# A change to a kernel

A Trainium2 kernel in raw Bass for eight cores. Each change is traced through the code before it is run; then its result is given, and at the end why.

## The inputs

The reference program's inputs, by name, type and shape, before any split over the cores:

~~~text
x: float32 [8, 112, 1024]
ctx_4096: float32 [8, 375, 1024]
L0_attn_W_in: float32 [4096, 1024]
L0_attn_conv_w: float32 [2048, 4]
L0_attn_conv_b: float32 [2048]
L0_attn_W_x: float32 [96, 2048]
L0_attn_W_dt: float32 [2048, 64]
L0_attn_b_dt: float32 [2048]
L0_attn_A_log: float32 [2048, 16]
L0_attn_D: float32 [2048]
L0_attn_W_out: float32 [1024, 2048]
L0_ffn_router_weight: float32 [64, 1024]
L0_ffn_router_bias: float32 [64]
L0_ffn_expert_bias: float32 [64, 1024]
~~~

## The kernel

This version passes the check below. Parts that the changes do not touch are left out, as marked.

~~~python
import concourse.bass as bass
from concourse import mybir
from contextlib import ExitStack
F32 = mybir.dt.float32
ALU = mybir.AluOpType
ACT = mybir.ActivationFunctionType
AX = mybir.AxisListType
NCORES = 8
L, H = 112, 1024
DI, NS, R, KC = 2048, 16, 64, 4
SK, E = 375, 64
P = 128
NI, NK = DI // P, H // P
HALF = H // 2
SSM = R + 2 * NS
SC = SK // 3
LN_EPS, RMS_EPS = 1e-5, 1e-6
LOG_EXP = "natural_log_exp_and_others"
GT = 4
NG = NI // GT
ST = 2
NU = 4
SUBS = NI // ST
UPS = NS // NU
UNITS = SUBS * UPS
# ... lines 26 to 56 stand in the diff
def decoder_layer(nc, x, ctx, ctx_t, w_in, w_out, w_x, w_dt, consts, means, w_router, b_router, e_bias, out):
    bc_rows = nc.dram_tensor("bc_rows", (2, NS * L), F32, kind="Internal").ap()
# ... lines 59 to 66 stand in the diff
        xn = sb("xn", [L, H])
        xnT = sb("xnT", [P, NK, L])
        xs = sb("xs", [P, NI, L])
        xd = sb("xd", [P, NI, L])
        wr = sb("wr", [P, SLOTS, NK * P])
        wx = sb("wx", [P, NI, SSM])
        wdt = sb("wdt", [R + 1, DI])
        cst = sb("cst", [P, NCONST])
        a_neg = sb("a_neg", [P, NI, NS])
        mean_w = sb("mean_w", [SSM, SSM])
        ident = sb("ident", [P, P])
        ssm = sb("ssm", [SSM, L])
        ssm_sq = sb("ssm_sq", [SSM, L])
        ssm_rs = sb("ssm_rs", [SSM, 2, L])
        ts = sb("ts", [R + 1, L])
        bc = sb("bc", [SSM, L])
        bc_all = sb("bc_all", [P, 2, NS, L])
# ... lines 84 to 95 stand in the diff
        rb = sb("rb", [P, E])
        eb = sb("eb", [E, H])
        ones = sb("ones", [P, 1])
        kmean = sb("kmean", [SC, 3])
        kmean_all = sb("kmean_all", [P, SK])
        logit = sb("logit", [L, E])
        eps = sb("eps", [P, 2])
        stats = sb("stats", [L, 3, 28])
        e_s = sb("e_s", [L, SK])
        eT = sb("eT", [SC, 3, L])
        sm = sb("sm", [L, 16])
        e_r = sb("e_r", [L, E])
        rest = sb("rest", [L, E])
        w_r = sb("w_r", [L, E])
        rT = sb("rT", [E, L])
        res = sb("res", [L, H])
        def const(name):
            at, n = CONST[name]
            return cst[:, at:at + n]
# ... lines 115 to 132 stand in the diff
        kT_in, kv_in, rw_in, eb_in = sem("kT_in"), sem("kv_in"), sem("rw_in"), sem("eb_in")
        w_used = sem("w_used")
        setup = sem("setup")
        ones_ready = sem("ones_ready")
        decay_zero = sem("decay_zero")
        stat = sem("stat")
        mv_ready, lv_ready, rs_ready, xn_ready = sem("mv_ready"), sem("lv_ready"), sem("rs_ready"), sem("xn_ready")
        xT_full = sem("xT_full")
# ... lines 141 to 153 stand in the diff
        out_done = sem("out_done")
        x1_ready, s_full, max_ready, e_ready, rec_ready = (sem(n) for n in ("x1_ready", "s_full", "max_ready", "e_ready", "rec_ready"))
        eT_full, eT_ready, pv_full, x2_ready = (sem(n) for n in ("eT_full", "eT_ready", "pv_full", "x2_ready"))
        l_full, rmax_ready, er_ready, top = (sem(n) for n in ("l_full", "rmax_ready", "er_ready", "top"))
        wr_ready, wT_full, wT_ready, wsum_ready = (sem(n) for n in ("wr_ready", "wT_full", "wT_ready", "wsum_ready"))
        kmean_ready, kmean_full, kmean_copied = sem("kmean_ready"), sem("kmean_full"), sem("kmean_copied")
        kT_centred, wsum_full, rw_centred = sem("kT_centred"), sem("wsum_full"), sem("rw_centred")
        last_hc, l_ready, esum_ready = sem("last_hc"), sem("l_ready"), sem("esum_ready")
# ... lines 162 to 169 stand in the diff
            return t[:, k * HALF:(k + 1) * HALF]
        def quarter(t, k):
            return t[:, k * QUARTER:(k + 1) * QUARTER]
        block = stack.enter_context(nc.Block())
        @block.sync
        def _(sp):
            def load_tile(n):
                kind, t = USES[n]
                src = {"x": w_in[t], "gate": w_in[(NI + t) % (2 * NI)], "out": w_out[t % NI]}[kind]
                if n >= SLOTS:
# ... lines 180 to 206 stand in the diff
            sp.dma_start(quarter(out, 3), quarter(res, 3)).then_inc(stored, 16)
            sp.wait_ge(stored, 48)
        @block.gpsimd
        def _(pool):
            pool.memset(ident[:, :], 0.0).then_inc(setup, 1)
            pool.memset(eps[:, 0:1], LN_EPS)
            pool.memset(eps[:, 1:2], RMS_EPS).then_inc(setup, 1)
# ... lines 214 to 220 stand in the diff
                d = dsk[:, tiles].unsqueeze(2).to_broadcast([P, GT, L])
                pool.tensor_tensor(xd[:, tiles, :], xs[:, tiles, :], d, ALU.mult).then_inc(xd_ready, 1)
            pool.wait_ge(const_in, 16)
            for g in range(NG):
                skip(g)
            pool.wait_ge(xd_ready, NG)
            for q in range(UNITS - 1):
                n0 = NU * (q % UPS)
                if q == 0:
                    pool.wait_ge(bc_copied, 2)
                elif q < UPS:
                    pool.wait_ge(bc_in[q - 1], 16)
                pool.wait_ge(scan_done, q + 1)
# ... lines 234 to 243 stand in the diff
                pool.tensor_tensor(kT[:, k, :], kT[:, k, :], kmean_all[:, :], ALU.add).then_inc(kT_centred, 1)
        @block.scalar
        def _(act):
            def norm_scale(k):
                act.wait_ge(mv_ready, k + 1)
                act.activation(stats[:, k, LOGV:LOGV + 1], stats[:, k, VAR:VAR + 1], ACT.Ln, bias=eps[0:L, 0:1]).then_inc(lv_ready, 1)
                act.wait_ge(lv_ready, k + 1)
                act.activation(stats[:, k, RSTD:RSTD + 1], stats[:, k, LOGV:LOGV + 1], ACT.Exp, scale=-0.5).then_inc(rs_ready, 1)
# ... lines 252 to 265 left out
            def silu(i):
                act.wait_ge(conv_step, (KC - 1) * (i + 1))
                act.activation(xs[:, i, :], xs[:, i, :], ACT.Silu).then_inc(x_silu, 1)
            for i in range(NI):
                act.wait_ge(w_used, USE[("x", i)] + 1)
                act.activation(xs[:, i, :], XB[i % 4][:, 0:L], ACT.Identity, bias=cb[:, i:i + 1],
                               scale=cw[:, i, KC - 1:KC]).then_inc(conv_started, 1)
                if i:
                    silu(i - 1)
# ... lines 275 to 283 stand in the diff
            def soft_exp(p):
                act.wait_ge(z_abs, p + 1)
                act.activation(soft[:, 1, 0:dt_columns(p)], soft[:, 0, 0:dt_columns(p)], ACT.Exp, scale=-1.0).then_inc(z_exp, 1)
            def soft_log(p):
                act.wait_ge(z_exp, p + 1)
# ... lines 289 to 294 stand in the diff
            def gate_log(g):
                act.wait_ge(g_exp, g + 1)
                act.activation(gate[:, 1, :], gate[:, 0, :], ACT.Ln, bias=1.0).then_inc(g_log, 1)
            def gate_sigmoid(g):
                act.wait_ge(g_log, g + 1)
                if g:
                    act.wait_ge(sg_ready, g)
# ... lines 302 to 320 stand in the diff
            def y_rows(s):
# ... lines 322 to 358 stand in the diff
                if c:
                    act.wait_ge(kmean_ready, c)
# ... lines 361 to 380 stand in the diff
            act.dma_start(quarter(out, 2), quarter(res, 2)).then_inc(stored, 16)
        @block.tensor
        def _(pe):
            def turn(o, i, start=True, stop=True):
                k = i.shape[0]
                return pe.matmul(o, lhsT=i, rhs=ident[0:k, 0:k], start=start, stop=stop, is_transpose=True)
            def rows_turn(k, src, ready, p):
                pe.wait_ge(ready, p + 1)
                a, b = PIECES[k][p]
                for j in range(a, b):
                    last = turn(XNT[k][p][:, (j - a) * L:(j - a + 1) * L], src[:, j * P:(j + 1) * P])
# ... lines 392 to 396 left out
            def project(what, o, ks=range(NK)):
                w = weights(what) if ks[0] == 0 else wr[:, USE[what] % SLOTS, :]
                for k in ks:
                    last = pe.matmul(o, lhsT=w[:, k * P:(k + 1) * P], rhs=xnT[:, k, :], start=(k == 0), stop=(k == NK - 1))
                if ks[-1] == NK - 1:
                    last.then_inc(w_used, 1)
            def x_tile(i, ks=range(NK)):
                if i >= 4 and ks[0] == 0:
                    pe.wait_ge(conv_step, (KC - 1) * (i - 3))
# ... lines 406 to 472 stand in the diff
                if t < NI - ST and k == 1:
                    last.then_inc(w_used, 1)
            def router_sums():
                pe.wait_ge(rw_in, 32)
                for k in range(NK):
                    last = pe.matmul(OUT[1][:, 0:E], lhsT=ones[:, :].to_broadcast([P, P]), rhs=rw[:, k, :],
# ... lines 479 to 495 stand in the diff
                pe.wait_ge(xT_ready, p + 1)
                x_tile(0, range(a, b))
            for i in range(1, NI):
                x_tile(i)
# ... lines 500 to 505 left out
            gate_tile(0, range(0, 5))
            for i in range(NI - 3, NI):
                ssm_tile(i)
            gate_tile(0, range(5, 8))
# ... lines 510 to 547 stand in the diff
            rows_turn(1, rows, x1_ready, 0)
            out_tile(NI - 1, [1])
            for p, (a, b) in enumerate(PIECES[1]):
# ... lines 551 to 557 stand in the diff
            router_sums()
            for c in range(3):
                pe.wait_ge(e_ready, min(c, 1) + 1)
                turn(ET[c][0:SC, 0:L], e_s[:, c * SC:(c + 1) * SC]).then_inc(eT_full, 1)
            for p, (at, n) in enumerate(((0, HALF), (HALF, QUARTER), (HALF + QUARTER, QUARTER))):
                for c in range(3):
# ... lines 564 to 566 left out
                    last = pe.matmul(PV[p][0:L, 0:n], lhsT=eT[:, c, :], rhs=kv[:, c, at:at + n],
                                     start=(c == 0), stop=(c == 2))
                last.then_inc(pv_full, 1)
            pe.wait_ge(rw_centred, 1)
            rows_turn(2, rows, x2_ready, 1)
            for p, (a, b) in enumerate(PIECES[2]):
                pe.wait_ge(xT_ready, BEFORE[2] + p + 1)
# ... lines 574 to 584 stand in the diff
                pe.matmul(MIX[p][0:L, 0:QUARTER], lhsT=rT[:, :], rhs=quarter(eb, p),
                          start=True, stop=True).then_inc(mix_full, 1)
        @block.vector
        def _(dve):
            def moments(k, p, columns):
                dve.bn_stats(stats[:, k, 6 * p:6 * p + 6], columns).then_inc(stat, 1)
            def norm_stats(k, pieces, total):
                dve.wait_ge(stat, total)
                dve.bn_aggr(stats[:, k, MEAN:VAR + 1], stats[:, k, 0:6 * pieces]).then_inc(mv_ready, 1)
# ... lines 594 to 600 left out
            for p in range(4):
                dve.tensor_scalar(quarter(xn, p), quarter(rows, p), stats[:, 0, MEAN:MEAN + 1], stats[:, 0, RSTD:RSTD + 1],
                                  ALU.subtract, ALU.mult).then_inc(xn_ready, 1)
            dve.wait_ge(a_exp, 1)
            dve.tensor_scalar(a_neg[:, :, :], a_neg[:, :, :], -1.0, None, ALU.mult).then_inc(a_ready, 1)
            dve.wait_ge(const_in, 16)
            for i in range(NI):
                dve.wait_ge(conv_started, i + 1)
                for back in range(1, KC):
                    if back > 1:
                        dve.wait_ge(conv_step, (KC - 1) * i + back - 1)
# ... lines 612 to 650 stand in the diff
                    dve.wait_ge(bc_in[q - 1], 16)
                if q >= DRIVES:
# ... lines 653 to 659 stand in the diff
                dve.wait_ge(decay_ready, q + 1)
                dve.wait_ge(drive_done, q + 1)
# ... lines 662 to 677 stand in the diff
                if q == UNITS - 1:
                    dve.wait_ge(scan_done, UNITS)
# ... lines 680 to 693 stand in the diff
                dve.tensor_tensor(half(rows, part), half(rows, part), OUT[part][0:L, :], ALU.add).then_inc(x1_ready, 1)
                dve.wait_ge(x1_ready, part + 1)
# ... lines 696 to 702 stand in the diff
            for c in range(3):
                dve.wait_ge(eT_full, c + 1)
                dve.tensor_copy(eT[:, c, :], ET[c][0:SC, 0:L]).then_inc(eT_ready, 1)
            dve.wait_ge(e_ready, 2)
            dve.tensor_tensor(sm[:, 1:2], sm[:, 10:11], sm[:, 11:12], ALU.add).then_inc(esum_ready, 1)
            dve.wait_ge(esum_ready, 1)
            dve.reciprocal(sm[:, 2:3], sm[:, 1:2]).then_inc(rec_ready, 1)
            dve.wait_ge(wsum_full, 1)
            dve.scalar_tensor_tensor(rw[:, :, :], OUT[1][:, 0:E].unsqueeze(1).to_broadcast([P, NK, E]), -1.0 / H, rw[:, :, :],
                                     ALU.mult, ALU.add).then_inc(rw_centred, 1)
            dve.wait_ge(rec_ready, 1)
            for p, (at, n) in enumerate(((0, HALF), (HALF, QUARTER), (HALF + QUARTER, QUARTER))):
                dve.wait_ge(pv_full, p + 1)
                dve.scalar_tensor_tensor(rows[:, at:at + n], PV[p][0:L, 0:n], sm[:, 2:3],
                                         rows[:, at:at + n], ALU.mult, ALU.add).then_inc(x2_ready, 1)
                dve.wait_ge(x2_ready, p + 1)
                for m in range(at // QUARTER, (at + n) // QUARTER):
                    moments(2, m, quarter(rows, m))
# ... lines 721 to 727 stand in the diff
            dve.wait_ge(top, 2)
            dve.tensor_scalar(sm[:, 3:4], sm[:, 8:9], -1.0, None, ALU.mult).then_inc(rmax_ready, 1)
            dve.match_replace(rest[:, :], sm[:, 8:16], logit[:, :], TAKEN).then_inc(top, 1)
            dve.wait_ge(top, 3)
            dve.wait_ge(er_ready, 1)
            dve.scalar_tensor_tensor(w_r[:, :], rest[:, :], TAKEN, e_r[:, :], ALU.is_equal, ALU.mult).then_inc(wr_ready, 1)
            dve.reciprocal(sm[:, 5:6], sm[:, 4:5]).then_inc(top, 1)
            dve.wait_ge(wr_ready, 1)
            dve.reduce_sum(sm[:, 7:8], w_r[:, :], AX.X).then_inc(wsum_ready, 1)
# ... lines 737 to 749 left out
def kernel(**inputs):
# ... lines 751 to 770 left out
    ctx_t = a["ctx_4096"].reshape(NCORES, SK, NK, P).transpose(0, 3, 2, 1)
# ... lines 772 to 775 left out
    args = [nc.dram_tensor(k, in_maps[0][k].shape, F32, kind="ExternalInput").ap() for k in order]
    args.append(nc.dram_tensor("out", (L, H), F32, kind="ExternalOutput").ap())
# ... lines 778 to 780 left out
~~~

## The check

Each version is built for the chip and then run in the instruction-level simulator with its race detector on. The run must end, and the outputs must be finite and agree with the reference within bounds. A version can fail by a data race, a semaphore race, a deadlock, NaN or inf, wrong values, a read of memory that it has not written, or a refusal by the build. The simulator fills memory that was never written with NaN and refuses most reads of bytes that still belong to an earlier tile.

## Change 1, to the kernel above

~~~diff
--- before.py
+++ after.py
@@ -26,31 +26,30 @@
 UPG = UNITS // NG
 W = GT * L
 LAG = 2
-DECAYS, DRIVES, STATES = 3, 3, 4
+DECAYS, DRIVES, STATES = 2, 3, 4
 SLOTS = 11
-GATE_AT = list(range(2 * GT)) + [11, 15, 19, 20]
-OUT_AT = [UPS * s + 8 + i for s in range(SUBS - 2) for i in range(ST)]
-JOBS = {}
-for _t, _u in enumerate(GATE_AT):
-    JOBS.setdefault(_u, []).append(("gate", GT + _t))
-for _t, _u in enumerate(OUT_AT):
-    JOBS.setdefault(_u, []).append(("out", _t))
-JOBS[UNITS] = [("out", t) for t in range(NI - 2 * ST, NI)]
-USES = [("x", t) for t in range(NI)] + [("gate", t) for t in range(GT)] + [j for u in sorted(JOBS) for j in JOBS[u]]
+USES = [("x", t) for t in range(NI)] + [("gate", t) for t in range(NI)] + [("out", t) for t in range(NI)]
 USE = {what: n for n, what in enumerate(USES)}
-AHEAD = NI + 2 * GT
+CONTEXT_AT = 2 * NI
 SSM_FROM = 6
 PIECES = [[(0, 2), (2, 4), (4, 6), (6, 8)], [(0, 4), (4, 8)], [(0, 4), (4, 6), (6, 8)]]
 BEFORE = [sum(len(p) for p in PIECES[:k]) for k in range(len(PIECES))]
 QUARTER = H // 4
 MEAN, VAR, LOGV, RSTD = range(24, 28)
-XD_POOL = [1, 2, 3, 4]
 TAKEN = -3.4028234663852886e38
 WARM = 5
-GATE_ACT = {1: 0, 5: 1, 9: 2, 21: 3}
-GATE_DVE = {3: 0, 7: 1, 11: 2, 23: 3}
-DT_PE, DT_ACT, DT_DVE = 2, 3, 5
-DT_PARTS = [(0, ST), (ST, GT)] + [(GT * g, GT * (g + 1)) for g in range(1, NG)]
+DT_PARTS = [(0, 2), (2, 4), (4, 8), (12, 16), (8, 12)]
+EARLY = 3
+GATE_TILES = {2: [4], 3: [5], 4: [6], 5: [7], 7: [8], 8: [9], 9: [10, 11], 11: [12], 12: [13], 13: [14], 14: [15]}
+DT_PE = {0: 1, 4: 2, 8: 3, 12: 4}
+OUT_TILES = {17 + t: t for t in range(NI - 2)}
+SOFT_ACT = {0: 1, 4: 2, 8: 3, 12: 4}
+LOG_ACT = {0: 1, 5: 2, 9: 3, 13: 4}
+COPY_ACT = {2: 1, 6: 2, 10: 3, 14: 4}
+STEP_DVE = {1: 1, 6: 2, 10: 3, 14: 4}
+DRIVE_DVE = {1: 1, 7: 2, 10: 3, 15: 4}
+GATE_ACT = {2: 0, 6: 1, 10: 2, 15: 3}
+GATE_DVE = {3: 0, 8: 1, 11: 2, 16: 3}
 CONST = {"conv_w": (0, NI * KC), "conv_b": (NI * KC, NI), "a_log": (NI * (KC + 1), NI * NS),
          "d_skip": (NI * (KC + 1 + NS), NI)}
 NCONST = NI * (KC + 2 + NS)
@@ -59,8 +58,8 @@
     with ExitStack() as stack:
         def sb(name, shape):
             return stack.enter_context(nc.sbuf_tensor(name, shape, F32))
-        def bank(name):
-            return stack.enter_context(nc.psum_tensor(name, [P, 512], F32))
+        def bank(name, banks=1):
+            return stack.enter_context(nc.psum_tensor(name, [P, 512 * banks], F32))
         def sem(name):
             return stack.enter_context(nc.semaphore(name))
         rows = sb("rows", [L, H])
@@ -84,12 +83,12 @@
         soft = sb("soft", [P, 3, W])
         gate = sb("gate", [P, 3, W])
         sg = sb("sg", [P, NI, L])
-        u = sb("u", [P, 2, GT, L])
-        decay = sb("decay", [P, DECAYS, NU, ST, L])
+        dt = sb("dt", [P, NI, L])
+        u_last = sb("u_last", [P, W])
         drv = sb("drv", [P, DRIVES, NU, ST, L])
         h = sb("h", [P, STATES, NU, ST, L])
         y_t = sb("y_t", [L, 2, ST * P])
-        v = sb("v", [P, 2, ST, L])
+        v = sb("v", [P, NI, L])
         kT = sb("kT", [P, NK, SK])
         kv = sb("kv", [SC, 3, H])
         rw = sb("rw", [P, NK, E])
@@ -115,18 +114,22 @@
         cw = const("conv_w").rearrange("p (i k) -> p i k", i=NI)
         cb = const("conv_b")
         dsk = const("d_skip")
-        Z = [bank("z0"), bank("z1")]
-        GB = bank("gate_bank")
-        Y = [bank("y0"), bank("y1")]
-        YT = bank("y_turned")
-        OUT = [bank("out0"), bank("out1")]
-        XB = [GB, OUT[1], YT, Y[1]]
-        XNT = [(Z[0], Z[1], OUT[0], Y[0]), (GB, YT), (GB, YT, Y[0])]
-        ET = (Z[0], GB, YT)
-        PV = (Y[0], Y[1], OUT[0])
-        MIX = (OUT[0], OUT[1], GB, YT)
-        DT_BANK = (Z[0], YT, Z[1], Z[0], Z[1])
-        GATE_BANK = [OUT[0], OUT[1], GB, GB]
+        D = [bank("decay0", 2), bank("decay1", 2)]
+        U, YB = bank("u"), bank("y")
+        M = [bank("shared0"), bank("shared1")]
+        DA, DB = [d[:, 0:512] for d in D], [d[:, 512:1024] for d in D]
+        decay = [d[:, 0:NU * ST * L].rearrange("p (n i t) -> p n i t", n=NU, i=ST) for d in D]
+        u = U[:, 0:W].rearrange("p (j t) -> p j t", j=GT)
+        Y, YT = YB[0:L, 0:ST * P], YB[:, ST * P:ST * (P + L)]
+        OUT = M
+        XB = [DA[0], DB[0], DA[1], DB[1]]
+        XNT = [(M[0], M[1], U, YB), (DA[1], DB[1]), (DA[1], DB[1], YB)]
+        KMEAN, SCORE, TURNED = DA[0], DB[0], DA[0]
+        ET = (DA[0], DA[1], DB[1])
+        PV = (YB, U, M[0])
+        MIX = (M[0], M[1], DA[1], DB[1])
+        DT_BANK = (M[0], M[0], M[1], M[0], M[1])
+        GATE_BANK = (M[1], M[0], M[1], M[0])
         x_in = [sem("x_in0"), sem("x_in1")]
         const_in, wx_in, wdt_in, mean_in = sem("const_in"), sem("wx_in"), sem("wdt_in"), sem("mean_in")
         w_in_sem = [sem(f"w_in{s}") for s in range(SLOTS)]
@@ -141,13 +144,13 @@
         xT_ready = sem("xT_ready")
         a_exp, a_ready = sem("a_exp"), sem("a_ready")
         conv_started, conv_step, x_silu = sem("conv_started"), sem("conv_step"), sem("x_silu")
-        xd_ready, xd_added = sem("xd_ready"), sem("xd_added")
+        xd_ready = sem("xd_ready")
         ssm_full, ssm_copied, sq_ready, mean_full = sem("ssm_full"), sem("ssm_copied"), sem("sq_ready"), sem("mean_full")
         ms_log, ms_rs, ts_ready, bc_ready = sem("ms_log"), sem("ms_rs"), sem("ts_ready"), sem("bc_ready")
         bc_full, bc_copied, bc_stored = sem("bc_full"), sem("bc_copied"), sem("bc_stored")
         bc_in = [sem(f"bc_in{c}") for c in range(1, UPS)]
         z_full, z_abs, z_exp, z_log = sem("z_full"), sem("z_abs"), sem("z_exp"), sem("z_log")
-        dt_ready, u_ready = sem("dt_ready"), sem("u_ready")
+        dt_ready, dt_copied, u_ready, u_moved = sem("dt_ready"), sem("dt_copied"), sem("u_ready"), sem("u_moved")
         g_exp, g_log, g_sig, sg_ready = sem("g_exp"), sem("g_log"), sem("g_sig"), sem("sg_ready")
         decay_ready, drive_done, scan_done, hc_done = sem("decay_ready"), sem("drive_done"), sem("scan_done"), sem("hc_done")
         summed, y_out, y_turned, v_ready = sem("summed"), sem("y_out"), sem("y_turned"), sem("v_ready")
@@ -162,8 +165,9 @@
         mix_full, res_ready, stored = (sem(n) for n in ("mix_full", "res_ready", "stored"))
         x3_ready = [sem("x3_ready0"), sem("x3_ready1")]
         def dt_part(tile):
-            part = [first <= tile < end for first, end in DT_PARTS].index(True)
-            return part, (tile - DT_PARTS[part][0]) * L
+            return [first <= tile < end for first, end in DT_PARTS].index(True)
+        def part_tiles(part):
+            return slice(*DT_PARTS[part])
         def dt_columns(part):
             return (DT_PARTS[part][1] - DT_PARTS[part][0]) * L
         def half(t, k):
@@ -180,27 +184,18 @@
                     sp.wait_ge(w_used, n - SLOTS + 1)
                 sp.dma_start(wr[:, n % SLOTS, :], src).then_inc(w_in_sem[n % SLOTS], 16)
             sp.dma_start(half(rows, 0), half(x, 0)).then_inc(x_in[0], 16)
-            def broadcast():
-                sp.wait_ge(bc_ready, 1)
-                sp.dma_start(bc_rows.rearrange("s (n t) -> (s n) t", n=NS), bc[R:SSM, :]).then_inc(bc_stored, 16)
-                sp.wait_ge(bc_stored, 16)
-                for c in range(1, UPS):
-                    part = bc_rows[:, c * NU * L:(c + 1) * NU * L]
-                    sp.dma_start(bc_all[:, :, c * NU:(c + 1) * NU, :].rearrange("p s n t -> p s (n t)"),
-                                 part.partition_broadcast(P)).then_inc(bc_in[c - 1], 16)
             for n in range(len(USES)):
-                if n == AHEAD:
-                    broadcast()
                 load_tile(n)
                 if n == SSM_FROM:
                     sp.dma_start(wx[:, :, :], w_x).then_inc(wx_in, 16)
                 if n == 11:
                     sp.dma_start(wdt[:, :], w_dt).then_inc(wdt_in, 16)
-            sp.dma_start(kv[:, :, :], ctx.rearrange("(c p) n -> p c n", p=SC)).then_inc(kv_in, 16)
-            sp.dma_start(kT[:, :, :], ctx_t).then_inc(kT_in, 16)
-            sp.dma_start(rw[:, :, :], w_router).then_inc(rw_in, 16)
-            sp.dma_start(rb[:, :], b_router[0, :].partition_broadcast(P)).then_inc(rw_in, 16)
-            sp.dma_start(eb[:, :], e_bias).then_inc(eb_in, 16)
+                if n == CONTEXT_AT:
+                    sp.dma_start(kv[:, :, :], ctx.rearrange("(c p) n -> p c n", p=SC)).then_inc(kv_in, 16)
+                    sp.dma_start(kT[:, :, :], ctx_t).then_inc(kT_in, 16)
+                    sp.dma_start(rw[:, :, :], w_router).then_inc(rw_in, 16)
+                    sp.dma_start(rb[:, :], b_router[0, :].partition_broadcast(P)).then_inc(rw_in, 16)
+                    sp.dma_start(eb[:, :], e_bias).then_inc(eb_in, 16)
             sp.wait_ge(res_ready, 2)
             sp.dma_start(half(out, 0), half(res, 0)).then_inc(stored, 16)
             sp.wait_ge(res_ready, 4)
@@ -214,7 +209,6 @@
             pool.wait_ge(setup, 2)
             pool.affine_select(out=ident[:, :], in_=ident[:, :], compare_op=ALU.not_equal, fill=1.0, base=0,
                                pattern=[[-1, P]], channel_multiplier=1).then_inc(setup, 1)
-            pool.memset(decay[:, :, :, :, 0:1].rearrange("p s n i t -> p (s n i) t"), 0.0).then_inc(decay_zero, 1)
             def skip(g):
                 pool.wait_ge(x_silu, GT * (g + 1))
                 tiles = slice(GT * g, GT * (g + 1))
@@ -234,10 +228,6 @@
                 c_n = bc_all[:, 1, n0:n0 + NU, :].unsqueeze(2).to_broadcast([P, NU, ST, L])
                 hc = h[:, q % STATES, :, :, :]
                 pool.tensor_tensor(hc, hc, c_n, ALU.mult).then_inc(hc_done, 1)
-                if q % UPS == 0 and q // UPS in XD_POOL:
-                    pool.wait_ge(hc_done, q + 1)
-                    first = h[:, q % STATES, 0, :, :]
-                    pool.tensor_tensor(first, first, xd[:, ST * (q // UPS):ST * (q // UPS + 1), :], ALU.add).then_inc(xd_added, 1)
             pool.wait_ge(kT_in, 16)
             pool.wait_ge(kmean_copied, 1)
             for k in range(NK):
@@ -275,9 +265,11 @@
             silu(NI - 1)
             act.preload_act_table_set(LOG_EXP)
             act.wait_ge(mean_full, 1)
-            act.activation(ssm_rs[:, 0, :], YT[0:SSM, 0:L], ACT.Ln, bias=eps[0:SSM, 1:2]).then_inc(ms_log, 1)
+            act.activation(ssm_rs[:, 0, :], M[0][0:SSM, 0:L], ACT.Ln, bias=eps[0:SSM, 1:2]).then_inc(ms_log, 1)
             act.wait_ge(ms_log, 1)
             act.activation(ssm_rs[:, 1, :], ssm_rs[:, 0, :], ACT.Exp, scale=-0.5).then_inc(ms_rs, 1)
+            act.wait_ge(bc_ready, 1)
+            act.dma_start(bc_rows.rearrange("s (n t) -> (s n) t", n=NS), bc[R:SSM, :]).then_inc(bc_stored, 16)
             def soft_abs(p):
                 act.wait_ge(z_full, p + 1)
                 act.activation(soft[:, 0, 0:dt_columns(p)], DT_BANK[p][:, 0:dt_columns(p)], ACT.Abs).then_inc(z_abs, 1)
@@ -289,6 +281,10 @@
                 if p:
                     act.wait_ge(dt_ready, p)
                 act.activation(soft[:, 2, 0:dt_columns(p)], soft[:, 1, 0:dt_columns(p)], ACT.Ln, bias=1.0).then_inc(z_log, 1)
+            def dt_copy(p):
+                act.wait_ge(*((u_ready, p + 1) if p in (1, EARLY) else (dt_ready, p + 1)))
+                act.copy(dt[:, part_tiles(p), :].rearrange("p i t -> p (i t)"),
+                         DT_BANK[p][:, 0:dt_columns(p)]).then_inc(dt_copied, 1)
             def gate_exp(g):
                 act.wait_ge(w_used, USE[("gate", GT * g + GT - 1)] + 1)
                 act.activation(gate[:, 0, :], GATE_BANK[g][:, 0:W], ACT.Exp, scale=-1.0).then_inc(g_exp, 1)
@@ -302,19 +298,18 @@
                 act.activation(gate[:, 2, :], gate[:, 1, :], ACT.Exp, scale=-1.0).then_inc(g_sig, 1)
             def bc_copy(s):
                 act.wait_ge(bc_full, s + 1)
-                act.copy(bc_all[:, s, 0:NU, :].rearrange("p n t -> p (n t)"),
-                         (Z[1], OUT[1])[s][:, 0:NU * L]).then_inc(bc_copied, 1)
+                act.copy(bc_all[:, s, 0:NU, :].rearrange("p n t -> p (n t)"), YB[:, 0:NU * L]).then_inc(bc_copied, 1)
             def decays(q, parts):
                 sub, n0 = q // UPS, NU * (q % UPS)
                 for part in parts:
                     n, i = part // ST, part % ST
                     tile = ST * sub + i
-                    p, at = dt_part(tile)
                     if part == 0:
-                        act.wait_ge(u_ready, p + 1)
+                        p = dt_part(tile)
+                        act.wait_ge(*((dt_copied, p) if p else (dt_ready, 1)))
                         if q >= DECAYS:
                             act.wait_ge(scan_done, q - DECAYS + 1)
-                    ins = act.activation(decay[:, q % DECAYS, n, i, 1:L], DT_BANK[p][:, at + 1:at + L], ACT.Exp,
+                    ins = act.activation(decay[q % DECAYS][:, n, i, 1:L], dt[:, tile, 1:L], ACT.Exp,
                                          scale=a_neg[:, tile, n0 + n:n0 + n + 1])
                     if part == NU * ST - 1:
                         ins.then_inc(decay_ready, 1)
@@ -322,37 +317,39 @@
                 act.wait_ge(summed, UPS * (s + 1))
                 if s >= 2:
                     act.wait_ge(y_turned, s - 1)
-                act.copy(y_t[:, s % 2, :], Y[s % 2][0:L, 0:ST * P]).then_inc(y_out, 1)
+                act.copy(y_t[:, s % 2, :], Y).then_inc(y_out, 1)
             soft_abs(0)
             soft_exp(0)
             soft_log(0)
-            for s in range(2):
-                bc_copy(s)
-            act.wait_ge(decay_zero, 1)
+            bc_copy(0)
+            act.wait_ge(decay_zero, 2)
             act.wait_ge(a_ready, 1)
-            decays(0, range(NU * ST))
+            decays(0, range(NU * ST // 2))
+            act.wait_ge(bc_stored, 16)
+            for c in range(1, UPS):
+                part = bc_rows[:, c * NU * L:(c + 1) * NU * L]
+                act.dma_start(bc_all[:, :, c * NU:(c + 1) * NU, :].rearrange("p s n t -> p s (n t)"),
+                              part.partition_broadcast(P)).then_inc(bc_in[c - 1], 16)
+            decays(0, range(NU * ST // 2, NU * ST))
+            bc_copy(1)
             for q in range(UNITS):
                 if q < UNITS - 1:
                     decays(q + 1, range(NU * ST // 2))
+                if q in COPY_ACT:
+                    dt_copy(COPY_ACT[q])
+                if q % UPS == 1 and q >= UPS:
+                    y_rows(q // UPS - 1)
+                if q in SOFT_ACT:
+                    soft_abs(SOFT_ACT[q])
+                    soft_exp(SOFT_ACT[q])
+                if q < UNITS - 1:
+                    decays(q + 1, range(NU * ST // 2, NU * ST))
+                if q in LOG_ACT:
+                    soft_log(LOG_ACT[q])
                 if q in GATE_ACT:
                     gate_exp(GATE_ACT[q])
-                if q - 1 in GATE_ACT:
-                    gate_log(GATE_ACT[q - 1])
-                if q % UPS == 2 and q >= UPS:
-                    y_rows(q // UPS - 1)
-                if q % UPG == DT_ACT and q // UPG < NG - 1:
-                    soft_abs(q // UPG + 2)
-                    soft_exp(q // UPG + 2)
-                if q < UNITS - 1:
-                    decays(q + 1, range(NU * ST // 2, NU * ST))
-                if q == 0:
-                    soft_abs(1)
-                    soft_exp(1)
-                    soft_log(1)
-                if q - 1 in GATE_ACT:
-                    gate_sigmoid(GATE_ACT[q - 1])
-                if q % UPG == DT_ACT + 1 and q // UPG < NG - 1:
-                    soft_log(q // UPG + 2)
+                    gate_log(GATE_ACT[q])
+                    gate_sigmoid(GATE_ACT[q])
             act.wait_ge(kv_in, 16)
             act.wait_ge(dt_ready, len(DT_PARTS))
             for c in range(3):
@@ -361,20 +358,20 @@
                 act.activation(soft[0:SC, :, :].rearrange("p s t -> p (s t)")[:, 0:H], kv[:, c, :], ACT.Identity,
                                scale=-1.0 / H, accum_out=kmean[:, c:c + 1]).then_inc(kmean_ready, 1)
             act.wait_ge(kmean_full, 1)
-            act.copy(kmean_all[:, :], Z[0][:, 0:SK]).then_inc(kmean_copied, 1)
+            act.copy(kmean_all[:, :], KMEAN[:, 0:SK]).then_inc(kmean_copied, 1)
             y_rows(SUBS - 1)
             norm_columns(1)
             norm_scale(1)
             act.wait_ge(max_ready, 1)
             for n, (a, b) in enumerate(((0, SC), (SC, SK))):
-                act.activation(e_s[:, a:b], Z[1][0:L, a:b], ACT.Exp, bias=sm[:, 0:1],
+                act.activation(e_s[:, a:b], SCORE[0:L, a:b], ACT.Exp, bias=sm[:, 0:1],
                                scale=stats[:, 1, RSTD:RSTD + 1], accum_out=sm[:, 10 + n:11 + n]).then_inc(e_ready, 1)
             norm_columns(2)
             norm_scale(2)
             act.wait_ge(rmax_ready, 1)
             act.activation(e_r[:, :], logit[:, :], ACT.Exp, bias=sm[:, 3:4], accum_out=sm[:, 4:5]).then_inc(er_ready, 1)
             act.wait_ge(wT_full, 1)
-            act.copy(rT[:, :], Z[0][0:E, 0:L]).then_inc(wT_ready, 1)
+            act.copy(rT[:, :], TURNED[0:E, 0:L]).then_inc(wT_ready, 1)
             act.wait_ge(wsum_ready, 4)
             act.activation(half(xn, 1), half(rows, 1), ACT.Identity, bias=sm[:, 9:10], scale=sm[:, 8:9]).then_inc(x3_ready[1], 1)
             act.wait_ge(res_ready, 3)
@@ -406,67 +403,69 @@
                 project(("x", i), XB[i % 4][:, 0:L], ks)
             def ssm_tile(i):
                 pe.wait_ge(x_silu, i + 1)
-                last = pe.matmul(Y[0][0:SSM, 0:L], lhsT=wx[:, i, :], rhs=xs[:, i, :], start=(i == 0), stop=(i == NI - 1))
+                last = pe.matmul(YB[0:SSM, 0:L], lhsT=wx[:, i, :], rhs=xs[:, i, :], start=(i == 0), stop=(i == NI - 1))
                 if i == NI - 1:
                     last.then_inc(ssm_full, 1)
             def gate_tile(t, ks=range(NK)):
                 g, j = t // GT, t % GT
-                if g == 1 and j == 0 and ks[0] == 0:
-                    pe.wait_ge(bc_copied, 2)
-                if g == 3 and j == 0 and ks[0] == 0:
-                    pe.wait_ge(sg_ready, 3)
+                if j == 0 and ks[0] == 0:
+                    if g == 1:
+                        pe.wait_ge(u_ready, 2)
+                        pe.wait_ge(dt_copied, 1)
+                    if g == 2:
+                        pe.wait_ge(u_ready, 3)
+                        pe.wait_ge(dt_copied, 2)
+                    if g == 3:
+                        pe.wait_ge(u_ready, EARLY + 1)
+                        pe.wait_ge(dt_copied, EARLY)
                 project(("gate", t), GATE_BANK[g][:, j * L:(j + 1) * L], ks)
             def dt_tiles(p):
-                if p >= 3:
-                    pe.wait_ge(decay_ready, UPG * (p - 2))
-                    pe.wait_ge(u_ready, p - 1)
-                for t in range(*DT_PARTS[p]):
-                    at = dt_part(t)[1]
-                    last = pe.matmul(DT_BANK[p][:, at:at + L], lhsT=wdt[:, t * P:(t + 1) * P], rhs=ts[:, :],
+                if p == 1:
+                    pe.wait_ge(dt_ready, 1)
+                if p >= 2:
+                    pe.wait_ge(sg_ready, p - 1)
+                for j, t in enumerate(range(*DT_PARTS[p])):
+                    last = pe.matmul(DT_BANK[p][:, j * L:(j + 1) * L], lhsT=wdt[:, t * P:(t + 1) * P], rhs=ts[:, :],
                                      start=True, stop=True)
                 last.then_inc(z_full, 1)
             def broadcast(s):
+                if s:
+                    pe.wait_ge(bc_copied, s)
                 for n in range(NU):
                     pick = ident[R:SSM, R + s * NS + n:R + s * NS + n + 1].to_broadcast([2 * NS, P])
-                    last = pe.matmul((Z[1], OUT[1])[s][:, n * L:(n + 1) * L], lhsT=pick, rhs=bc[R:SSM, :],
+                    last = pe.matmul(YB[:, n * L:(n + 1) * L], lhsT=pick, rhs=bc[R:SSM, :],
                                      start=True, stop=True)
                 last.then_inc(bc_full, 1)
             def sum_states(q):
                 sub = q // UPS
-                o = Y[sub % 2]
+                if q == 0:
+                    pe.wait_ge(bc_copied, 2)
                 if q % UPS == 0:
-                    if sub >= 2:
-                        pe.wait_ge(y_out, sub - 1)
-                    if sub in XD_POOL:
-                        pe.wait_ge(xd_added, XD_POOL.index(sub) + 1)
-                    else:
-                        pe.wait_ge(xd_ready, sub // 2 + 1)
-                        for i in range(ST):
-                            turn(o[0:L, i * P:(i + 1) * P], xd[:, ST * sub + i, :], start=(i == 0), stop=False)
+                    if sub:
+                        pe.wait_ge(v_ready, sub)
+                    pe.wait_ge(xd_ready, sub // 2 + 1)
+                    for i in range(ST):
+                        turn(Y[:, i * P:(i + 1) * P], xd[:, ST * sub + i, :], start=(i == 0), stop=False)
                 pe.wait_ge(*((hc_done, q + 1) if q < UNITS - 1 else (last_hc, 1)))
                 for n in range(NU):
                     for i in range(ST):
                         end = q % UPS == UPS - 1 and n == NU - 1 and i == ST - 1
-                        begin = q % UPS == 0 and n == 0 and i == 0 and sub in XD_POOL
-                        last = turn(o[0:L, i * P:(i + 1) * P], h[:, q % STATES, n, i, :], start=begin, stop=end)
+                        last = turn(Y[:, i * P:(i + 1) * P], h[:, q % STATES, n, i, :], start=False, stop=end)
                 last.then_inc(summed, 1)
             def y_back(s):
                 pe.wait_ge(y_out, s + 1)
-                if s == 0:
-                    pe.wait_ge(decay_ready, UPG)
-                if s:
-                    pe.wait_ge(v_ready, s)
                 for i in range(ST):
                     last = turn(YT[:, i * L:(i + 1) * L], y_t[:, s % 2, i * P:(i + 1) * P])
                 last.then_inc(y_turned, 1)
             def out_tile(t, parts=range(2)):
-                s, i = t // ST, t % ST
                 if t == 0:
-                    pe.wait_ge(sg_ready, 2)
+                    pe.wait_ge(sg_ready, NG)
+                    pe.wait_ge(u_ready, len(DT_PARTS))
+                    pe.wait_ge(dt_copied, len(DT_PARTS) - 1)
                 w = weights(("out", t))
-                pe.wait_ge(v_ready, s + 1)
+                pe.wait_ge(v_ready, t // ST + 1)
                 for k in parts:
-                    last = pe.matmul(OUT[k][0:L, :], lhsT=v[:, s % 2, i, :], rhs=w[:, k * HALF:(k + 1) * HALF],
+                    last = pe.matmul(OUT[k][0:L, :], lhsT=v[:, t, :], rhs=w[:, k * HALF:(k + 1) * HALF],
                                      start=(t == 0), stop=(t == NI - 1))
                     if t == NI - 1:
                         last.then_inc(out_done, 1)
@@ -479,17 +478,16 @@
                                      start=(k == 0), stop=(k == NK - 1))
                 last.then_inc(wsum_full, 1)
             def context_means():
-                pe.wait_ge(u_ready, NG)
-                pe.wait_ge(decay_ready, UPG * (NG - 1))
+                pe.wait_ge(scan_done, UNITS - 1)
                 pe.wait_ge(kmean_ready, 3)
                 for c in range(3):
-                    last = turn(Z[0][:, c * SC:(c + 1) * SC], kmean[:, c:c + 1].to_broadcast([SC, P]))
+                    last = turn(KMEAN[:, c * SC:(c + 1) * SC], kmean[:, c:c + 1].to_broadcast([SC, P]))
                 last.then_inc(kmean_full, 1)
             def keep_warm(count, o):
                 for _ in range(count):
                     pe.matmul(o[:, 0:P], lhsT=ident[:, :], rhs=ident[:, :], start=True, stop=True)
             pe.wait_ge(setup, 3)
-            keep_warm(10, Y[0])
+            keep_warm(10, YB)
             for p in range(len(PIECES[0])):
                 rows_turn(0, xn, xn_ready, p)
             for p, (a, b) in enumerate(PIECES[0]):
@@ -510,38 +508,38 @@
             gate_tile(1, range(0, 2))
             pe.wait_ge(mean_in, 16)
             pe.wait_ge(sq_ready, 1)
-            pe.matmul(YT[0:SSM, 0:L], lhsT=mean_w[:, :], rhs=ssm_sq[:, :], start=True, stop=True).then_inc(mean_full, 1)
+            pe.matmul(M[0][0:SSM, 0:L], lhsT=mean_w[:, :], rhs=ssm_sq[:, :], start=True, stop=True).then_inc(mean_full, 1)
             gate_tile(1, range(2, 7))
             pe.wait_ge(wdt_in, 16)
             pe.wait_ge(ones_ready, 2)
             pe.wait_ge(ts_ready, 1)
-            for p in range(2):
-                dt_tiles(p)
+            dt_tiles(0)
             pe.wait_ge(bc_ready, 1)
-            for s in range(2):
-                broadcast(s)
+            broadcast(0)
             gate_tile(1, range(7, 8))
-            gate_tile(2)
-            gate_tile(3)
-            for q in range(UNITS + 1):
-                if q % UPS == 3 and q // UPS >= 1:
+            gate_tile(2, range(0, 6))
+            broadcast(1)
+            gate_tile(2, range(6, 8))
+            for q in range(UNITS):
+                if q in DT_PE:
+                    dt_tiles(DT_PE[q])
+                if q == 0:
+                    gate_tile(3)
+                first = q >= UPS and q % UPS == 2
+                if q >= LAG and not first:
+                    sum_states(q - LAG)
+                for t in GATE_TILES.get(q, []):
+                    gate_tile(t)
+                if q in OUT_TILES:
+                    out_tile(OUT_TILES[q])
+                if q % UPS == 1 and q >= UPS:
                     y_back(q // UPS - 1)
-                if q % UPG == DT_PE and q // UPG < NG - 1:
-                    if q // UPG == 0:
-                        pe.wait_ge(bc_copied, 2)
-                    dt_tiles(q // UPG + 2)
-                if q >= LAG and q < UNITS:
+                if first:
                     sum_states(q - LAG)
-                for kind, t in JOBS.get(q, []):
-                    if q < UNITS:
-                        (gate_tile if kind == "gate" else out_tile)(t)
-            out_tile(NI - 4)
             sum_states(UNITS - 2)
             context_means()
             sum_states(UNITS - 1)
-            out_tile(NI - 3, [0])
             y_back(SUBS - 1)
-            out_tile(NI - 3, [1])
             for t in (NI - 2, NI - 1):
                 out_tile(t, [0])
             out_tile(NI - 2, [1])
@@ -551,7 +549,7 @@
                 pe.wait_ge(xT_ready, BEFORE[1] + p + 1)
                 for k in range(a, b):
                     pe.wait_ge(kT_centred, k + 1)
-                    last = pe.matmul(Z[1][0:L, 0:SK], lhsT=xnT[:, k, :], rhs=kT[:, k, :], start=(k == 0), stop=(k == NK - 1))
+                    last = pe.matmul(SCORE[0:L, 0:SK], lhsT=xnT[:, k, :], rhs=kT[:, k, :], start=(k == 0), stop=(k == NK - 1))
                     if k == 1:
                         rows_turn(1, rows, x1_ready, 1)
             last.then_inc(s_full, 1)
@@ -574,11 +572,11 @@
                 for k in range(a, b):
                     if k == 2:
                         rows_turn(2, rows, x2_ready, 2)
-                    last = pe.matmul(Z[1][0:L, 0:E], lhsT=xnT[:, k, :], rhs=rw[:, k, :], start=(k == 0), stop=(k == NK - 1))
+                    last = pe.matmul(SCORE[0:L, 0:E], lhsT=xnT[:, k, :], rhs=rw[:, k, :], start=(k == 0), stop=(k == NK - 1))
             last.then_inc(l_full, 1)
-            keep_warm(WARM, Y[0])
+            keep_warm(WARM, YB)
             pe.wait_ge(wr_ready, 1)
-            turn(Z[0][0:E, 0:L], w_r[:, :]).then_inc(wT_full, 1)
+            turn(TURNED[0:E, 0:L], w_r[:, :]).then_inc(wT_full, 1)
             pe.wait_ge(wT_ready, 1)
             pe.wait_ge(eb_in, 16)
             for p in range(4):
@@ -612,39 +610,48 @@
                     dve.scalar_tensor_tensor(xs[:, i, back:L], XB[i % 4][:, 0:L - back],
                                              cw[:, i, KC - 1 - back:KC - back], xs[:, i, back:L],
                                              ALU.mult, ALU.add).then_inc(conv_step, 1)
+            dve.wait_ge(conv_step, (KC - 1) * NI)
+            for s in range(DECAYS):
+                dve.memset(decay[s][:, :, :, 0:1].rearrange("p n i t -> p (n i) t"), 0.0).then_inc(decay_zero, 1)
             dve.wait_ge(ssm_full, 1)
-            dve.tensor_copy(ssm[:, :], Y[0][0:SSM, 0:L]).then_inc(ssm_copied, 1)
+            dve.tensor_copy(ssm[:, :], YB[0:SSM, 0:L]).then_inc(ssm_copied, 1)
             dve.wait_ge(ssm_copied, 1)
             dve.tensor_tensor(ssm_sq[:, :], ssm[:, :], ssm[:, :], ALU.mult).then_inc(sq_ready, 1)
             dve.wait_ge(ms_rs, 1)
             dve.tensor_tensor(ts[0:R, :], ssm[0:R, :], ssm_rs[0:R, 1, :], ALU.mult).then_inc(ts_ready, 1)
             dve.tensor_tensor(bc[R:SSM, :], ssm[R:SSM, :], ssm_rs[R:SSM, 1, :], ALU.mult).then_inc(bc_ready, 1)
             def step_sizes(p):
+                z = DT_BANK[p][:, 0:dt_columns(p)]
+                o = z if p else dt[:, part_tiles(p), :].rearrange("p i t -> p (i t)")
+                dve.wait_ge(z_log, p + 1)
+                dve.scalar_tensor_tensor(o, z, 0.0, soft[:, 2, 0:dt_columns(p)], ALU.max, ALU.add).then_inc(dt_ready, 1)
+            def drive_inputs(p):
                 first, end = DT_PARTS[p]
-                g, j = first // GT, first % GT
-                z = DT_BANK[p][:, 0:dt_columns(p)]
-                dve.wait_ge(z_log, p + 1)
-                dve.scalar_tensor_tensor(z, z, 0.0, soft[:, 2, 0:dt_columns(p)], ALU.max, ALU.add).then_inc(dt_ready, 1)
-                dve.wait_ge(dt_ready, p + 1)
-                if g >= 2:
-                    dve.wait_ge(drive_done, UPG * (g - 1))
-                dve.tensor_tensor(u[:, g % 2, j:j + end - first, :].rearrange("p i t -> p (i t)"), z,
-                                  xs[:, first:end, :].rearrange("p i t -> p (i t)"), ALU.mult).then_inc(u_ready, 1)
+                j = first % GT
+                z = DT_BANK[p][:, 0:dt_columns(p)] if p else dt[:, part_tiles(p), :].rearrange("p i t -> p (i t)")
+                o = u_last[:, :] if p == EARLY else U[:, j * L:(j + end - first) * L]
+                dve.wait_ge(*((dt_ready, p + 1) if p in (0, 1, EARLY) else (dt_copied, p)))
+                if p != EARLY and first // GT:
+                    dve.wait_ge(drive_done, UPG * (first // GT))
+                dve.tensor_tensor(o, z, xs[:, first:end, :].rearrange("p i t -> p (i t)"), ALU.mult).then_inc(u_ready, 1)
+            def move_early():
+                dve.wait_ge(u_ready, EARLY + 1)
+                dve.wait_ge(drive_done, UPG * (NG - 1))
+                dve.tensor_copy(U[:, 0:W], u_last[:, :]).then_inc(u_moved, 1)
             def silu_gate(g):
                 dve.wait_ge(g_sig, g + 1)
                 dve.tensor_tensor(sg[:, GT * g:GT * (g + 1), :].rearrange("p i t -> p (i t)"), GATE_BANK[g][:, 0:W],
                                   gate[:, 2, :], ALU.mult).then_inc(sg_ready, 1)
             def gated(s):
                 dve.wait_ge(y_turned, s + 1)
-                if s >= 2:
-                    dve.wait_ge(w_used, USE[("out", ST * (s - 2) + ST - 1)] + 1)
                 dve.wait_ge(sg_ready, s // 2 + 1)
-                dve.tensor_tensor(v[:, s % 2, :, :].rearrange("p i t -> p (i t)"), YT[:, 0:ST * L],
+                dve.tensor_tensor(v[:, ST * s:ST * (s + 1), :].rearrange("p i t -> p (i t)"), YT,
                                   sg[:, ST * s:ST * (s + 1), :].rearrange("p i t -> p (i t)"),
                                   ALU.mult).then_inc(v_ready, 1)
             def drive(q):
-                g, sub, n0 = q // UPG, q // UPS, NU * (q % UPS)
-                dve.wait_ge(u_ready, dt_part(ST * sub)[0] + 1)
+                sub, n0 = q // UPS, NU * (q % UPS)
+                p = dt_part(ST * sub)
+                dve.wait_ge(*((u_moved, 1) if p == EARLY else (u_ready, p + 1)))
                 if q == 0:
                     dve.wait_ge(bc_copied, 1)
                 elif q < UPS:
@@ -653,7 +660,7 @@
                     dve.wait_ge(scan_done, q - DRIVES + 1)
                 i0 = ST * (sub % 2)
                 dve.tensor_tensor(drv[:, q % DRIVES, :, :, :],
-                                  u[:, g % 2, i0:i0 + ST, :].unsqueeze(1).to_broadcast([P, NU, ST, L]),
+                                  u[:, i0:i0 + ST, :].unsqueeze(1).to_broadcast([P, NU, ST, L]),
                                   bc_all[:, 0, n0:n0 + NU, :].unsqueeze(2).to_broadcast([P, NU, ST, L]),
                                   ALU.mult).then_inc(drive_done, 1)
             def scan(q):
@@ -662,16 +669,27 @@
                 if q >= STATES:
                     dve.wait_ge(summed, q - STATES + 1)
                 dve.tensor_tensor_scan(h[:, q % STATES, :, :, :].rearrange("p n i t -> p (n i t)"),
-                                       decay[:, q % DECAYS, :, :, :].rearrange("p n i t -> p (n i t)"),
+                                       D[q % DECAYS][:, 0:NU * ST * L],
                                        drv[:, q % DRIVES, :, :, :].rearrange("p n i t -> p (n i t)"),
                                        0.0, ALU.mult, ALU.add).then_inc(scan_done, 1)
             step_sizes(0)
+            drive_inputs(0)
             drive(0)
             for q in range(UNITS):
+                if q in DRIVE_DVE and DRIVE_DVE[q] not in (1, EARLY):
+                    drive_inputs(DRIVE_DVE[q])
+                if q == UPG * (NG - 1) - 1:
+                    move_early()
                 if 0 < q < UNITS - 1:
                     drive(q + 1)
-                if q == UNITS - 1:
-                    gated(SUBS - 2)
+                if q in STEP_DVE:
+                    step_sizes(STEP_DVE[q])
+                if q in DRIVE_DVE and DRIVE_DVE[q] in (1, EARLY):
+                    drive_inputs(DRIVE_DVE[q])
+                if q in GATE_DVE:
+                    silu_gate(GATE_DVE[q])
+                if q % UPS == 2 and q >= UPS:
+                    gated(q // UPS - 1)
                 scan(q)
                 if q == 0:
                     drive(1)
@@ -680,14 +698,6 @@
                     hc = h[:, q % STATES, :, :, :]
                     dve.tensor_tensor(hc, hc, bc_all[:, 1, NS - NU:NS, :].unsqueeze(2).to_broadcast([P, NU, ST, L]),
                                       ALU.mult).then_inc(last_hc, 1)
-                if q == 1:
-                    step_sizes(1)
-                if q in GATE_DVE:
-                    silu_gate(GATE_DVE[q])
-                if q % UPG == DT_DVE and q // UPG < NG - 1:
-                    step_sizes(q // UPG + 2)
-                if q % UPS == 3 and 1 <= q // UPS < SUBS - 1:
-                    gated(q // UPS - 1)
             gated(SUBS - 1)
             for part in range(2):
                 dve.wait_ge(out_done, part + 1)
@@ -696,7 +706,7 @@
                 moments(1, part, half(rows, part))
             norm_stats(1, 2, 4)
             dve.wait_ge(s_full, 1)
-            dve.reduce_max(sm[:, 7:8], Z[1][0:L, 0:SK], AX.X, negate=True).then_inc(top, 1)
+            dve.reduce_max(sm[:, 7:8], SCORE[0:L, 0:SK], AX.X, negate=True).then_inc(top, 1)
             dve.wait_ge(top, 1)
             dve.wait_ge(rs_ready, 2)
             dve.tensor_tensor(sm[:, 0:1], sm[:, 7:8], stats[:, 1, RSTD:RSTD + 1], ALU.mult).then_inc(max_ready, 1)
@@ -721,7 +731,7 @@
             norm_stats(2, 4, 8)
             dve.wait_ge(l_full, 1)
             dve.wait_ge(rs_ready, 3)
-            dve.scalar_tensor_tensor(logit[:, :], Z[1][0:L, 0:E], stats[:, 2, RSTD:RSTD + 1], rb[0:L, :],
+            dve.scalar_tensor_tensor(logit[:, :], SCORE[0:L, 0:E], stats[:, 2, RSTD:RSTD + 1], rb[0:L, :],
                                      ALU.mult, ALU.add).then_inc(l_ready, 1)
             dve.wait_ge(l_ready, 1)
             dve.max(sm[:, 8:16], logit[:, :]).then_inc(top, 1)
~~~

### Trace

1. The diff, hunk by hunk.
- Constants: DECAYS goes to 2; the use order becomes x, gate, out; DT_PARTS becomes (0,2),(2,4),(4,8),(12,16),(8,12); per-unit tables replace JOBS. SUBS = 8, UPS = 4, UNITS = 32, UPG = 8.
- `bank` takes a bank count. SBUF: `u` and `decay` go, `dt` and `u_last` come, `v` grows.
- PSUM: D is two pairs of banks, then U, YB, M[0], M[1]. Y and YT share YB; gates, dt parts and OUT share M.
- Semaphores: `xd_added` goes; `dt_copied` and `u_moved` come.
- SP: the broadcast moves to ACT, and the context loads move to n = 32.
- Pool: the decay memset and the xd add go.
- ACT: dt copies, y_rows at q%4 == 1, new tables.
- PE: new waits and a new order of gate, dt, out, y_back and sums.
- DVE: memsets of D, split step_sizes and drive_inputs, move_early.

2. Does it fit? PSUM uses 2·2 + 4 = 8 banks, exactly all. SBUF bytes per partition: dt +7168, u_last +1792, v 7168 − 1792 = +5376, u −3584, decay −10752. The net is 0.

3. Is D initialised and free when decays begin? XB uses the four D banks. The DVE waits `conv_step` at 3·16 before its memsets, and each conv step follows `conv_started`, so PE and ACT have finished with the banks. ACT waits `decay_zero` 2. Column 0 comes from the memset and 1:L from the activation. For q ≥ 2 `scan_done` q−1 guards reuse: decays(2) waits 1, decays(31) waits 30. While ACT writes D[q%2], the scan reads the other pair. The Trainium skill's PSUM page makes any two engines in one bank and quadrant an error, and these are different banks.

4. Scan operands: data0 is D (PSUM), data1 is drv (SBUF). That is one PSUM tensor, within the limit that page gives for VectorE. step_sizes and drive_inputs also read at most one PSUM tensor.

5. M[0] in order, from the mean to OUT[0]: mean, dt0, dt1, gate1, dt3, gate3, OUT[0].
- dt_tiles(0) follows `ts_ready`, after ACT's Ln of the mean.
- dt_tiles(1) waits `dt_ready` 1.
- Gate tile 4 (q = 2) waits `u_ready` 2 and `dt_copied` 1, the last readers of dt1.
- dt_tiles(3) (q = 8) waits `sg_ready` 2.
- Gate tile 12 (q = 11) waits `u_ready` 4 and `dt_copied` 3.
- out_tile(0) waits `sg_ready` 4.
ACT and DVE alternate by `z_log`, `dt_ready`, `u_ready` and `dt_copied`, with p = 1 and 3 copied after u and p = 2 and 4 before u. No unordered pair is left among these uses.

6. M[1], from gate0 to OUT[1]: gate0, dt2 (`sg_ready` 1), gate2 (`u_ready` 3, `dt_copied` 2), dt4 (`sg_ready` 3), OUT[1] (`u_ready` 5, `dt_copied` 4). Ordered likewise.

7. U: drive_inputs(2) at q = 7 waits `drive_done` 8, and drive(7) is issued at q = 6. drive_inputs(4) at q = 15 waits 16; drive(15) is issued at q = 14. move_early at q = 23 waits 24; drive(23) is issued at q = 22. drive(24) has tile 12, part 3, and waits `u_moved` 1. Part 4 serves units 16 to 23 through `u_ready` 5. The swapped part order holds.

8. YB: broadcast(1) waits `bc_copied` 1 and sum_states(0) waits 2. At a new sub PE waits `v_ready` sub, hence the DVE's YT read, and ACT's Y read is behind `y_out`. The start of y_back clears bits only after Y has been copied. This closes.

9. The first y cycle for progress: PE q = 5 does sum_states(3), then gate tile 7, then y_back(0), which waits `y_out` 1. ACT's y_rows(0) at q = 5 needs `summed` 4, which that sum_states(3) gives. gated(0) at DVE q = 6 needs `y_turned` 1; PE q = 6 then runs sum_states(4), whose `v_ready` 1 wait is met. No cycle there.

10. Can every out tile get its `v_ready`? `OUT_TILES = {17 + t: t for t in range(NI - 2)}` puts t at q = 17 + t, and out_tile waits `pe.wait_ge(v_ready, t // ST + 1)`. gated(s) stands at DVE q = 4(s+1)+2 and waits `y_turned` s+1; y_back(s) stands at PE q = 4(s+1)+1.
- t = 0, q = 17: needs 1, available since gated(0) at unit 6.
- t = 8, q = 25: needs 5; y_back(4) was issued at q = 21.
- t = 10, q = 27: needs 6; y_back(5) was issued at q = 25.
- t = 12, q = 29: needs 12//2 + 1 = 7, so gated(6), so y_back(6), which is itself at PE q = 29.

11. The order inside unit 29 decides:
`if q in OUT_TILES:`
`    out_tile(OUT_TILES[q])`
then
`if q % UPS == 1 and q >= UPS:`
`    y_back(q // UPS - 1)`.
So out_tile(12) precedes y_back(28//4 − 1 + 0), where 29//4 − 1 = 6. Before it only y_back(0) to y_back(5) were issued, leaving `y_turned` at 6. `v_ready` has one incrementer, gated, once per sub, in order, and gated(6) at DVE unit 30 waits `y_turned` 7. `v_ready` therefore stops at 6. PE holds at `v_ready` 7 and cannot reach the instruction that would raise `y_turned`, because the wait stands in front of it on PE's own in-order stream.

12. Does anything else free it? y_back has one other call, y_back(SUBS−1), after the loop on the same queue. gated(7) follows gated(6). `y_out` 7 can arrive from ACT, since sum_states(27) was issued earlier in q = 29, but only y_back uses it. DVE blocks at gated(6) before scan(30); ACT and Pool then block on later `scan_done` values. The left-out PE lines come before the unit loop or inside helpers with other counts, so none can stand between these two calls.

13. Remaining places: context_means waits `scan_done` 31, so scan(30), the last reader of D[0], is past before KMEAN is written. bc_rows is stored and `bc_stored` 16 awaited before the re-reads. `v` has a slot per tile, so the dropped `w_used` wait is not needed. Weight uses stay in USES order.

14. No earlier race, refusal or unwritten read was found. The cycle PE `v_ready` 7 → DVE `y_turned` 7 → PE y_back(6) does not depend on timing, so the run is expected to stop at unit 29 with all engines waiting.

Verdict before the run: it deadlocks (chance of passing: 3 in 100).

### Result

The version deadlocked.

~~~text
DeadlockException: Deadlock detected!
simulate(): machine quiescent with 19 timeline(s) still parked — deadlock:
  Core 0: PE waits for DVE, DVE waits for PE.
  Core 0: PE is stuck at I-1549 (Matmult, kernel.py:468): v_ready (Sem171) is 6 and must be >= 7. DVE I-2105 (TensorTensor, kernel.py:648) would add 1, but comes 1 instruction after I-2104, where DVE is stuck; 1 more instruction would add to it.
  Core 0: DVE is stuck at I-2104 (EventSemaphore, just before kernel.py:648): y_turned (Sem170) is 6 and must be >= 7. PE I-1553 (Matmult, kernel.py:383) would add 1, but comes 3 instructions after I-1549, where PE is stuck; 1 more instruction would add to it.
  Core 0: SP is stuck at I-146 (DMACopy, kernel.py:200): res_ready (Sem200) is 0 and must be >= 2. DVE I-2186 (TensorScalarPtr, kernel.py:758) would add 1, but comes 47 instructions after I-2104, where DVE is stuck; 3 more instruc
~~~

## Trying a fix

Steps 10 to 12 found this fault. PE at `v_ready` 6, needing 7, is out_tile(12); DVE at `y_turned` 6, needing 7, is gated(6). SP's `res_ready` wait is a consequence; its line is cut. A repair must issue y_back(6) before out_tile(12), keeping `OUT_TILES`.

~~~diff
--- before.py
+++ after.py
@@ -531,8 +531,8 @@
                 for t in GATE_TILES.get(q, []):
                     gate_tile(t)
+                if q % UPS == 1 and q >= UPS:
+                    y_back(q // UPS - 1)
                 if q in OUT_TILES:
                     out_tile(OUT_TILES[q])
-                if q % UPS == 1 and q >= UPS:
-                    y_back(q // UPS - 1)
                 if first:
                     sum_states(q - LAG)
~~~

In unit 29, sum_states(27) lets ACT raise `y_out` to 7, y_back(6) then raises `y_turned` to 7, and gated(6) releases out_tile(12). Only units 17, 21, 25 and 29 change order. YB keeps its order: finished sums, Y copied, y_back, next sub. Semaphore counts and space stay. The remaining risk is a fault in the tail, where the reused D, U, M and YB banks were never reached; the printed waits there appear to order them. Chance of passing: 89 in 100.

The patched version passed the check.

The pass confirms that this order lets PE finish and that the check finds no second fault in the tail; the patched version was not run on a chip. The patch cures the fault and keeps the tables. It gives up issuing an output tile ahead of y_back's `y_out` wait in units 17, 21, 25 and 29. Shifting `OUT_TILES` one unit later would also break this cycle by the printed counts, but was not run.

## Why change 1 failed

The rule comes from the code and the message: a wait placed on an in-order stream ahead of an instruction that its only producer depends on is never met. The starting kernel was protected: tile 12 came after the unit loop by `out_tile(NI - 4)`, while y_back(6) ran at q = 31, first in its unit. A chip would hang too: the Trainium skill's debugging-hangs page lists unsatisfiable semaphore waits as a cause of hangs.

The trace in hindsight. The forecast was right. Steps 10 and 11 decided it, with the counts and the two waits that the message names.

Step 12 has two false statements beside its sound conclusion.
- "ACT and Pool then block on later `scan_done` values" is wrong for ACT. Its last such wait, in decays(31), is for 30, and scans 0 to 29 give 30. By the printed code ACT goes on to `act.wait_ge(kmean_full, 1)`. Pool does wait for 31.
- "The left-out PE lines come before the unit loop or inside helpers" is wrong: lines 564 to 566 stand after the loop, in the `PV` product. "with other counts" was a guess about unseen lines; the message settles the pair.

No second fault was named, and the patched version passed without another change.

To carry over. When a change reorders work on one engine's queue, find for each wait whose place changed the increment that completes its count. Check that nothing this increment depends on stands behind the wait on the same queue, including the order inside one unit.
